# A change to a kernel

A Trainium2 kernel in raw Bass. Each change is traced through the code before it is run; then its result is given, and at the end why.

## The kernel

This version passes the check below. Parts that the changes do not touch are left out, as marked.

~~~python
import numpy as np
import concourse.bass as bass
from concourse import mybir
from contextlib import ExitStack
def gnn_stack_kernel(nc, x_in, adj, k1, b1, g1, be1, k2, b2, g2, be2,
                     w_l1, a_l1, a2_0, a2_1, a2_2, a2_3, w_l3, a_l3, out):
    fp32, i32 = mybir.dt.float32, mybir.dt.int32
    fp16, bf16, u8 = mybir.dt.float16, mybir.dt.bfloat16, mybir.dt.uint8
    ALU = mybir.AluOpType
    ACT = mybir.ActivationFunctionType
    AXX = mybir.AxisListType.X
    P = 128
    B, N, D = x_in.shape
    T = N // P
# ... lines 15 to 18 left out
    NT = B * T
    LN_EPS, BN_EPS, SLOPE = 1e-5, 1e-3, 0.2
# ... lines 21 to 28 left out
    with ctx:
# ... lines 30 to 41 left out
        ident = sb("ident", [P, P])
        ones = sb("ones", [P, P])
        k1_sb = sb("k1_sb", [P, C0])
        k2_sb = sb("k2_sb", [P, O2, P])
        b1_sb, g1_sb, be1_sb = sb("b1_sb", [P, O2]), sb("g1_sb", [P, O2]), sb("be1_sb", [P, O2])
        b2_sb, g2_sb, be2_sb = sb("b2_sb", [P, 1]), sb("g2_sb", [P, 1]), sb("be2_sb", [P, 1])
        mhalf = sb("mhalf", [P, T])
        ident_bf = sb("ident_bf", [P, P], bf16)
        k1T = sb("k1T", [P, O2, P])
        deg_all, sq_all = sb("deg_all", [P, NT]), sb("sq_all", [P, NT])
        rdeg_all = sb("rdeg_all", [P, NT])
        g_acc = sb("g_acc", [P, P + 1])
        k12, c_rep = sb("k12", [P, P]), sb("c_rep", [P, P])
        mean1, rstd_1, scale1, shift1 = (sb(n, [P, O2]) for n in ("mean1", "rstd_1", "scale1", "shift1"))
        stats_2 = sb("stats_2", [P, B * CH, 6])
        r_top = sb("r_top", [P, B])
        rec_top = sb("rec_top", [P, 3, T])
        spread = sb("spread", [P, O2])
        bound_B = sb("bound_B", [P, 1])
        norm_W = sb("norm_W", [P, 1])
        ps = ctx.enter_context(nc.psum_tensor("ps", [P, 8, HALF], fp32))
        weights_in = sem("weights_in")
        ident_zero, ident_ready = sem("ident_zero"), sem("ident_ready")
        wT_made, wT_kept, reps_made = sem("wT_made"), sem("wT_kept"), sem("reps_made")
        v_made, k1T_made = sem("v_made"), sem("k1T_made")
        store_ctx = ctx.enter_context(ExitStack())
        def pair(k):
            return ps[:, 2 * k:2 * k + 2, :].rearrange("p a b -> p (a b)")
        loads0 = [(k1_sb[:, :], k1), (k2_sb[:, :, :], k2.rearrange("(o p) d -> p o d", p=P)),
                  (b1_sb[:, :], b1.rearrange("(o p) -> p o", p=P)), (g1_sb[:, :], g1.rearrange("(o p) -> p o", p=P)),
                  (be1_sb[:, :], be1.rearrange("(o p) -> p o", p=P)),
                  (b2_sb[:, :], b2.rearrange("(p o) -> p o", o=1)), (g2_sb[:, :], g2.rearrange("(p o) -> p o", o=1)),
                  (be2_sb[:, :], be2.rearrange("(p o) -> p o", o=1))]
        with nc.allow_non_contiguous_dma("small weight vectors"), nc.Block() as block:
            @block.sync
            def _(sp):
                for dst, src in loads0:
                    sp.dma_start(dst, src).then_inc(weights_in, 16)
            @block.gpsimd
            def _(pool):
                pool.memset(ident[:, :], 0.0).then_inc(ident_zero, 1)
                pool.memset(mhalf[:, :], -0.5)
                pool.wait_ge(ident_zero, 1)
                pool.affine_select(out=ident[:, :], in_=ident[:, :], compare_op=ALU.not_equal, fill=1.0,
                                   base=0, pattern=[[-1, P]], channel_multiplier=1).then_inc(ident_ready, 1)
            @block.tensor
            def _(pe):
                pe.wait_ge(weights_in, 16 * len(loads0))
                pe.wait_ge(ident_ready, 1)
                for o in range(O2):
                    last = nc.tensor.transpose(ps[:, o, 0:P], k1_sb[:, o * P:o * P + P], ident[:, :])
                last.then_inc(k1T_made, 1)
            @block.vector
            def _(dve):
                dve.memset(ones[:, :], 1.0)
                dve.wait_ge(ident_ready, 1)
                nc.vector.tensor_copy(ident_bf[:, :], ident[:, :])
                dve.wait_ge(k1T_made, 1)
                for o in range(O2):
                    nc.vector.tensor_copy(k1T[:, o, :], ps[:, o, 0:P])
        whT_dram = nc.dram_tensor("whT_scratch", (B, P, N), fp32).ap()
        maskT_dram = nc.dram_tensor("maskT_scratch", (B, P, T, N), bf16).ap()
        pTf_dram = nc.dram_tensor("pTf_scratch", (B, P, N), fp32).ap()
        NT = B * T
        RSCALE = 1024.0
        ROW_MAX = 6e4
        X0W = 2 * P + 1
        GW = P + 1
        maskT = sb("maskT", [P, B, T, N], u8, store_ctx)
        NA = 4
        with ExitStack() as a_ctx:
            def sba(name, shape, dt=fp32):
                return sb(name, shape, dt, a_ctx)
            adj_r = sba("adj_r", [P, NA, N], i32)
            adj_b = sba("adj_b", [P, 2, T, N], bf16)
            xa = sba("xa", [P, T, P])
            x0 = sba("x0", [P, 2, T, X0W], fp16)
# ... lines 119 to 134 stand in the diff
                def _(sp):
                    def graph(b, first):
                        if not first:
                            sp.wait_ge(a_h, b)
                        sp.dma_start(xa[:, :, :], x_v[b]).then_inc(a_x_in, 16)
                        for r in range(T):
                            if not (first and r < NA):
                                sp.wait_ge(a_adj_used, b * T + r - NA + 1)
                            sp.dma_start(adj_r[:, r % NA, :], adj[b, r * P:r * P + P, :]).then_inc(a_adj_in[r % NA], 16)
                    graph(0, True)
                    with sp.Fori(1, B) as b:
                        graph(b, False)
                @block.gpsimd
                def _(pool):
                    with pool.Fori(0, B) as b:
                        pool.wait_ge(a_var, b + 1)
                        pool.tensor_tensor(rs_a[:, :], rs_a[:, :], mhalf[:, :], ALU.pow).then_inc(a_rstd, 1)
                @block.vector
                def _(dve):
                    def head(b, par, c):
                        if c == 0:
                            dve.wait_ge(a_x_in, b * 16 + 16)
                            for t in range(T):
                                nc.vector.bn_stats(st_a[:, t, :], xa[:, t, :])
                            dve.drain()
                            for t in range(T):
# ... lines 161 to 207 stand in the diff
                        head(0, 0, c)
                    graph(0, 0, True, False)
                    with dve.Fori(0, B // 2 - 1) as k:
                        graph(k * 2 + 1, 1, False, False)
# ... lines 212 to 246 stand in the diff
                                pe.wait_ge(a_kept, n - 1)
                            for r in range(T):
# ... lines 249 to 272 stand in the diff
            eg, cov, m_row = sbm("eg", [P, GW]), sbm("cov", [P, P]), sbm("m_row", [1, P])
            z, sk2, shr = sbm("z", [P, C0]), sbm("sk2", [P, O2, P]), sbm("shr", [P, O2, P])
            var_1, inv_var = sbm("var_1", [P, O2]), sbm("inv_var", [P, O2])
            (m_eg, m_row_made, m_row_kept, m_mm, m_cov, m_u, m_z, m_var_made, m_var, m_rstd, m_scaled, m_k12) = (stage_sem(n) for n in (
                "m_eg", "m_row_made", "m_row_kept", "m_mm", "m_cov", "m_u", "m_z", "m_var_made", "m_var", "m_rstd", "m_scaled", "m_k12"))
            with nc.Block() as block:
                @block.gpsimd
                def _(pool):
                    pool.wait_ge(m_var, 1)
                    pool.tensor_tensor(rstd_1[:, :], var_1[:, :], mhalf[:, 0:O2], ALU.pow).then_inc(m_rstd, 1)
                @block.tensor
                def _(pe):
                    pe.wait_ge(m_eg, 1)
                    nc.tensor.transpose(ps[0:1, 0, 0:P], eg[:, P:GW], ident[:, :]).then_inc(m_row_made, 1)
                    pe.wait_ge(m_row_kept, 1)
                    nc.tensor.matmul(ps[:, 1, 0:P], m_row[0:1, :], m_row[0:1, :], start=True, stop=True).then_inc(m_mm, 1)
                    pe.wait_ge(m_cov, 1)
                    nc.tensor.matmul(ps[:, 2, 0:C0], cov[:, :], k1_sb[:, :], start=True, stop=True).then_inc(m_u, 1)
                    pe.wait_ge(m_z, 1)
                    for o in range(O2):
                        nc.tensor.matmul(ps[:, 3, o:o + 1], z[:, o * P:o * P + P], ones[:, 0:1], start=True, stop=True)
                        last = nc.tensor.matmul(ps[:, 3, O2 + o:O2 + o + 1], k1_sb[:, o * P:o * P + P], eg[:, P:GW],
                                                start=True, stop=True)
                    last.then_inc(m_var_made, 1)
                    pe.wait_ge(m_scaled, 1)
                    for o in range(O2):
                        nc.tensor.matmul(ps[:, 4, 0:P], k1T[:, o, :], sk2[:, o, :], start=(o == 0), stop=(o == O2 - 1))
                    for o in range(O2):
                        last = nc.tensor.matmul(ps[:, 5, 0:P], shr[:, o, :], k2_sb[:, o, :], start=(o == 0), stop=(o == O2 - 1))
                    last.then_inc(m_k12, 1)
                @block.vector
                def _(dve):
                    nc.vector.tensor_scalar(eg[:, :], g_acc[:, :], 1.0 / (B * N), None, ALU.mult).then_inc(m_eg, 1)
                    dve.wait_ge(m_row_made, 1)
                    nc.vector.tensor_copy(m_row[:, :], ps[0:1, 0, 0:P]).then_inc(m_row_kept, 1)
                    dve.wait_ge(m_mm, 1)
                    nc.vector.tensor_tensor(cov[:, :], eg[:, 0:P], ps[:, 1, 0:P], ALU.subtract).then_inc(m_cov, 1)
                    dve.wait_ge(m_u, 1)
                    nc.vector.tensor_tensor(z[:, :], k1_sb[:, :], ps[:, 2, 0:C0], ALU.mult).then_inc(m_z, 1)
                    dve.wait_ge(m_var_made, 1)
                    nc.vector.tensor_scalar(var_1[:, :], ps[:, 3, 0:O2], 0.0, BN_EPS, ALU.max, ALU.add).then_inc(m_var, 1)
                    nc.vector.tensor_copy(spread[:, :], ps[:, 3, O2:2 * O2])
                    dve.drain()
                    nc.vector.tensor_tensor(spread[:, :], spread[:, :], spread[:, :], ALU.mult)
                    nc.vector.reciprocal(inv_var[:, :], var_1[:, :])
                    dve.drain()
                    nc.vector.tensor_tensor(spread[:, :], spread[:, :], inv_var[:, :], ALU.mult)
                    nc.vector.tensor_tensor(mean1[:, :], b1_sb[:, :], ps[:, 3, O2:2 * O2], ALU.add)
                    dve.drain()
                    nc.vector.tensor_tensor(shift1[:, :], b1_sb[:, :], mean1[:, :], ALU.subtract)
                    dve.wait_ge(m_rstd, 1)
                    nc.vector.tensor_tensor(scale1[:, :], rstd_1[:, :], g1_sb[:, :], ALU.mult)
                    dve.drain()
                    nc.vector.tensor_tensor(shift1[:, :], shift1[:, :], scale1[:, :], ALU.mult)
                    dve.drain()
                    nc.vector.tensor_tensor(shift1[:, :], shift1[:, :], be1_sb[:, :], ALU.add)
                    dve.drain()
                    for o in range(O2):
                        nc.vector.tensor_scalar(sk2[:, o, :], k2_sb[:, o, :], scale1[:, o:o + 1], None, ALU.mult)
                        last = nc.vector.tensor_scalar(shr[:, o, :], ones[:, :], shift1[:, o:o + 1], None, ALU.mult)
                    last.then_inc(m_scaled, 1)
                    dve.wait_ge(m_k12, 1)
                    nc.vector.tensor_copy(k12[:, :], ps[:, 4, 0:P])
                    nc.vector.tensor_copy(c_rep[:, :], ps[:, 5, 0:P])
        with ExitStack() as b_ctx:
            def sbb(name, shape, dt=fp32):
                return sb(name, shape, dt, b_ctx)
            whT_b = sbb("whT_b", [P, 2, N])
            mask_b = sbb("mask_b", [P, 2, T, N], bf16)
            row = sbb("row", [P, T, P])
            rdg_b = sbb("rdg_b", [P, T])
            row_hi, row_lo = sbb("row_hi", [P, 2, T, P], fp16), sbb("row_lo", [P, 2, T, P], fp16)
            pT_b = sbb("pT_b", [P, 2, N])
            b_whT_in = [stage_sem(f"b_whT_in{k}") for k in range(2)]
            b_mask_out = [stage_sem(f"b_mask_out{k}") for k in range(2)]
            b_pT_out = [stage_sem(f"b_pT_out{k}") for k in range(2)]
# ... lines 349 to 354 left out
            with nc.Block() as block:
                @block.sync
                def _(sp):
                    def load(b, par, fresh):
                        if not fresh:
                            sp.wait_ge(b_row_made, b - 1)
                        sp.dma_start(whT_b[:, par, :], whT_dram[bass.ds(b, 1)].rearrange("a p n -> (a p) n")).then_inc(b_whT_in[par], 16)
                    def save(b, par):
                        sp.wait_ge(b_mask, (b + 1) * MC)
                        sp.dma_start(maskT_dram[bass.ds(b, 1)].rearrange("a p t n -> (a p) t n"), mask_b[:, par, :, :]).then_inc(b_mask_out[par], 16)
                        sp.wait_ge(b_pT, b + 1)
                        sp.dma_start(pTf_dram[bass.ds(b, 1)].rearrange("a p n -> (a p) n"), pT_b[:, par, :]).then_inc(b_pT_out[par], 16)
                    load(0, 0, True)
                    load(1, 1, True)
                    with sp.Fori(0, B // 2 - 1) as k:
# ... lines 370 to 378 left out
                def _(dve):
                    def graph(b, par, fresh):
                        dve.drain()
                        nc.vector.tensor_copy(rdg_b[:, :], rdeg_all[:, bass.ds(b * T, T)])
                        dve.wait_ge(b_row_made, b + 1)
                        nc.vector.tensor_tensor(row[:, :, :], psR.rearrange("p (t d) -> p t d", t=T),
                                                c_rep[:, :].unsqueeze(1).to_broadcast([P, T, P]), ALU.add)
                        dve.drain()
                        nc.vector.tensor_scalar(rdg_b[:, :], rdg_b[:, :], RSCALE, None, ALU.mult)
                        dve.drain()
                        nc.vector.tensor_tensor(row[:, :, :], row[:, :, :],
                                                rdg_b[:, :].unsqueeze(2).to_broadcast([P, T, P]), ALU.mult)
                        dve.drain()
                        nc.vector.tensor_reduce(r_top[:, bass.ds(b, 1)], row[:, :, :].rearrange("p t d -> p (t d)"), AXX, ALU.max,
                                                apply_absolute_value=True)
                        dve.drain()
                        nc.vector.tensor_scalar(row[:, :, :], row[:, :, :], ROW_MAX, -ROW_MAX, ALU.min, ALU.max).then_inc(b_row, 1)
                        dve.wait_ge(b_hi, b + 1)
                        nc.vector.tensor_tensor(row_lo[:, par, :, :], row[:, :, :], row_hi[:, par, :, :], ALU.subtract).then_inc(b_lo, 1)
                    def stats(b, par):
                        dve.wait_ge(b_pT, b + 1)
                        for c in range(CH):
                            last = nc.vector.bn_stats(stats_2[:, bass.ds(b * CH + c, 1), :].rearrange("p a s -> p (a s)"),
                                                      pT_b[:, par, c * HALF:(c + 1) * HALF])
                        last.then_inc(b_stats, 1)
                    graph(0, 0, True)
                    graph(1, 1, True)
                    with dve.Fori(0, B // 2 - 1) as k:
                        for par in range(2):
                            stats(k * 2 + par, par)
                            graph(k * 2 + 2 + par, par, False)
# ... lines 410 to 412 left out
                def _(act):
                    def widen(b, par, m):
                        nc.scalar.copy(mask_b[:, par, m * TC:(m + 1) * TC, :],
                                       maskT[:, bass.ds(b, 1), m * TC:(m + 1) * TC, :].rearrange("p a t n -> p (a t) n")).then_inc(b_mask, 1)
                    def graph(b, par, k, fresh):
                        if not fresh:
                            act.wait_ge(b_mask_out[par], k * 16)
                            act.wait_ge(b_p_made, b - 1)
                        for m in range(MC // 2):
                            widen(b, par, m)
                        act.wait_ge(b_row, b + 1)
                        nc.scalar.copy(row_hi[:, par, :, :], row[:, :, :]).then_inc(b_hi, 1)
                        for m in range(MC // 2, MC):
                            widen(b, par, m)
                    def people(b, par, k, fresh):
# ... lines 428 to 431 left out
                        nc.scalar.activation(pT_b[:, par, :], psP[par], ACT.Identity, bias=b2_sb[:, 0:1],
                                             scale=1.0 / RSCALE).then_inc(b_pT, 1)
                    graph(0, 0, 0, True)
                    graph(1, 1, 0, True)
                    people(0, 0, 0, True)
                    graph(2, 0, 1, False)
                    people(1, 1, 0, True)
                    graph(3, 1, 1, False)
                    with act.Fori(1, B // 2 - 1) as k:
                        for par in range(2):
                            people(k * 2 + par, par, k, False)
                            graph(k * 2 + 2 + par, par, k + 1, False)
# ... lines 444 to 446 left out
                def _(pe):
# ... lines 448 to 473 left out
                    with pe.Fori(1, B // 2 - 1) as k:
# ... lines 475 to 491 left out
        with nc.allow_non_contiguous_dma("small weight vectors"), nc.Block() as block:
# ... lines 493 to 497 left out
            def _(pe):
                pe.wait_ge(weights_in, 16 * (len(loads0) + len(loads1)))
                nc.tensor.transpose(ps[:, 0, 0:P], w1_sb[:, :], ident[:, :])
                nc.tensor.transpose(ps[:, 1, 0:P], w3_sb[:, :], ident[:, :]).then_inc(wT_made, 1)
# ... lines 502 to 521 left out
        STEEP = 2.0 ** 64
# ... lines 523 to 526 left out
        with ExitStack() as c_ctx:
# ... lines 528 to 582 left out
                S["B", n] = csem(f"B_{n}")
            S["B", "ring"] = [csem(f"B_ring{k}") for k in range(4)]
# ... lines 585 to 591 left out
            with nc.Block() as block:
# ... lines 593 to 597 left out
                def _(pe):
                    nc.tensor.transpose(ps[0:1, 0, 0:P], a2_sb[:, 0:1], ident[:, :]).then_inc(c_arow_made, 1)
# ... lines 600 to 604 left out
                def _(dve):
# ... lines 606 to 617 left out
                    nc.vector.tensor_scalar(pen_id[:, :], ident[:, :], PEN, None, ALU.mult)
# ... lines 619 to 645 left out
                    nc.vector.tensor_tensor(sh_2[:, :], be2_sb[:, :], sh_2[:, :], ALU.subtract)
            with nc.Block() as block:
                @block.sync
                def _(sp):
                    def load_mask(x, ring_x, slots, used, b, j):
                        if not (isinstance(b, int) and b == 0 and j < slots):
                            sp.wait_ge(used, b * T + j - slots + 1)
                        sp.dma_start(ring_x[:, j % slots, :], maskT_dram[bass.ds(b, 1), :, j, :].rearrange("a p n -> (a p) n")) \
                            .then_inc(S[x, "ring"][j % slots], 16)
                    def load_q(b):
                        if not (isinstance(b, int) and b == 0):
                            sp.wait_ge(S["A", "qT_made"], b)
                        sp.dma_start(qT[:, :], pTf_dram[bass.ds(b, 1)].rearrange("a p n -> (a p) n")).then_inc(S["A", "q_in"], 16)
                    def run(i, hasC, hasB, hasA, next_q):
                        if hasA:
                            if not isinstance(i, int) or i > 0:
                                sp.wait_ge(S["A", "done"], i)
                            sp.dma_start(xA[:, :, :], x_v[bass.ds(i, 1)].rearrange("a p t d -> (a p) t d")).then_inc(S["A", "x_in"], 16)
# ... lines 664 to 675 left out
                        if hasC:
                            sp.wait_ge(S["C", "done"], i - 1)
                            sp.dma_start(out_v[bass.ds(i - 2, 1)].rearrange("a p t d -> (a p) t d"), xC[:, :, :]).then_inc(S["C", "out"], 16)
# ... lines 679 to 692 left out
                    with sp.Fori(2, B - 1) as i:
# ... lines 694 to 699 left out
                def _(pool):
# ... lines 701 to 712 left out
                    with pool.Fori(2, B) as i:
# ... lines 714 to 716 left out
                def _(dve):
# ... lines 718 to 734 left out
                    def normed(x, b, src, dst, relu):
                        dve.wait_ge(S[x, "rstd"], b + 1)
                        for t in range(T):
                            last = nc.vector.tensor_scalar(dst[:, t, 0:P], src[:, t, :], mv_c[x][:, t, 0:1], rs_c[x][:, t:t + 1],
                                                           ALU.subtract, ALU.mult)
                        if relu:
                            dve.drain()
                            last = nc.vector.tensor_scalar(dst[:, :, 0:P], dst[:, :, 0:P], 0.0, None, ALU.max)
                        last.then_inc(S[x, "h"], 1)
# ... lines 744 to 746 left out
                    def exponents(x, b, slot):
# ... lines 748 to 751 left out
                        nc.vector.tensor_scalar(te[:, :], cols[:, :, 0], top[:, 0:1], None, ALU.subtract)
# ... lines 753 to 767 left out
                    def low(x, b, k):
                        dve.wait_ge(S[x, "hi"], 2 * b + k + 1)
                        nc.vector.tensor_tensor(fac[x][:, k, :, PW:XW], prod[:, k, :, :], fac[x][:, k, :, 0:PW],
                                                ALU.subtract).then_inc(S[x, "fac"], 1)
# ... lines 772 to 776 left out
                    def make_neg(x, b, j):
                        dve.wait_ge(S[x, "pos"], b * T + j + 1)
                        nc.vector.tensor_tensor(masks[x][:, 1, j, :], ring[x][:, j % MR, :], masks[x][:, 0, j, :],
                                                ALU.subtract).then_inc(S[x, "mask"], 1)
# ... lines 781 to 784 left out
                    def quotients():
# ... lines 786 to 790 left out
                        nc.vector.reciprocal(rec[:, :], rec[:, :])
                        dve.drain()
                    def off_tile(b, j):
                        dve.wait_ge(S["B", "ring"][j % 4], (b * (T // 4) + j // 4 + 1) * 16)
                        nc.vector.tensor_scalar(off[:, j % 4, :], off[:, j % 4, :], 1.0, 0.0, ALU.subtract, ALU.min).then_inc(S["B", "off"], 1)
# ... lines 796 to 799 left out
                    def run(i, hasC, hasB, hasA):
# ... lines 801 to 815 left out
                        if hasB:
                            normed("B", i - 1, xB, hV, True)
# ... lines 818 to 826 left out
                        if hasA:
                            normed("A", i, xA, hN, False)
                        if hasC:
                            gather("C", i - 2, 4, 0)
                        if hasB:
                            dve.wait_ge(S["B", "hi"], i)
                            nc.vector.tensor_tensor(g_lo[:, :], hTB[:, :], g_hi[:, :], ALU.subtract)
                            dve.wait_ge(S["B", "ahi"], i)
                            nc.vector.tensor_tensor(ag_lo[:, :], ahB[:, :], ag_hi[:, :], ALU.subtract).then_inc(S["B", "lo"], 1)
# ... lines 836 to 894 left out
                        for c in range(T):
# ... lines 896 to 899 left out
                            if hasB:
                                dve.wait_ge(S["B", "tile"], (i - 1) * T + c + 1)
                                nc.vector.tensor_scalar(recB[:, c:c + 1], Q_SLOTS[c % 2][:, 0, P:PW], TINY, None, ALU.max)
                                dve.drain()
                                nc.vector.reciprocal(recB[:, c:c + 1], recB[:, c:c + 1])
# ... lines 905 to 918 left out
                        if hasB:
                            normed("C", i - 1, xC, hN, False)
# ... lines 921 to 948 left out
                    with dve.Fori(2, B) as i:
# ... lines 950 to 953 left out
                def _(act):
                    def up(x, b, c, q, before):
# ... lines 956 to 958 left out
                        elif before:
                            act.wait_ge(S[before[0], "agg"], (before[1] + 1) * T + c - 1)
                        nc.scalar.mul(up_part[:, c % 2, :], Q_SLOTS[q][:, 0, 0:XW], ex[x][:, 2, c:c + 1]).then_inc(S[x, "up"], 1)
                    def relu_hT(x, b, slot):
                        act.wait_ge(S[x, "hT_made"], b + 1)
                        nc.scalar.activation(hT[:, :], P_SLOTS[slot], ACT.Relu).then_inc(S[x, "hT"], 1)
# ... lines 965 to 969 left out
                    def indicate(x, b, j):
# ... lines 971 to 975 left out
                                act.wait_ge(S["B", "tile"], (b + 1) * T)
                        nc.scalar.activation(masks[x][:, 0, j, :], s_row[x][:, :], ACT.Relu, bias=steep_t[x][:, j:j + 1],
                                             scale=STEEP).then_inc(S[x, "ind"], 1)
# ... lines 979 to 984 left out
                    def score_exps(b, j):
# ... lines 986 to 988 left out
                        nc.scalar.activation(lk[:, j % 2, :], P_SLOTS[j % 2], ACT.Exp, scale=1.0 - SLOPE)
                        nc.scalar.activation(wts[:, j, :], P_SLOTS[j % 2], ACT.Exp, bias=shiftB[:, 0:1],
                                             scale=SLOPE).then_inc(S["B", "exps"], 1)
                    def run(i, hasC, hasB, hasA):
                        for c in range(T):
                            if hasC:
                                up("C", i - 2, c, c % 2, ("A", i - 1) if hasB and hasA or not isinstance(i, int) or i == B else ("C", i - 3))
                            if c == 3 and hasB:
# ... lines 997 to 1000 left out
                                nc.scalar.mul(ahB[:, :], hTB[:, :], a2_use[:, 0:1]).then_inc(S["B", "ah"], 1)
# ... lines 1002 to 1060 left out
                    with act.Fori(2, B) as i:
# ... lines 1062 to 1065 left out
                def _(pe):
# ... lines 1067 to 1082 left out
                    def turn_h(x, b, src, slot, used):
                        take(free_p, slot, S[x, used], b + 1)
                        pe.wait_ge(S[x, "h"], b + 1)
                        for t in range(T):
                            last = nc.tensor.transpose(P_SLOTS[slot][:, t * P:t * P + P], src[:, t, 0:P], ident[:, :])
# ... lines 1088 to 1138 left out
                        last.then_inc(S["B", "tile"], 1)
                    def run(i, hasC, hasB, hasA):
                        for c in range(T):
                            if hasC:
                                attend("C", i - 2, c, c % 2)
                            if c == 1 and hasA:
                                take(free_p, 1, S["A", "x1"], i + 1)
                                pe.wait_ge(S["A", "q"], i + 1)
                                for t in range(T):
                                    last = nc.tensor.transpose(P_SLOTS[1][:, t * P:t * P + P], qT[:, t * P:t * P + P], ident[:, :])
# ... lines 1149 to 1184 left out
                    with pe.Fori(2, B) as i:
# ... lines 1186 to 1198 left out
        with nc.Block() as block:
            @block.vector
            def _(dve):
                nc.vector.tensor_tensor(apart[:, :], sq_all[:, :], deg_all[:, :], ALU.subtract)
# ... lines 1203 to 1255 left out
        def any_norm_dve(dve, count):
# ... lines 1257 to 1264 left out
            for t in range(T):
                nc.vector.tensor_scalar(cen[:, t, :], xg[:, t, :], lmv[:, t, 0:1], lrs[:, t:t + 1], ALU.subtract, ALU.mult)
            dve.drain()
            nc.vector.tensor_scalar(hg[:, :, :], cen[:, :, :], 0.0, None, ALU.max).then_inc(h_ready, 1)
        with nc.allow_non_contiguous_dma("column blocks of adj"), nc.Block() as block:
            @block.sync
            def _(sp):
                with sp.If(sp.value_load(redo[0:1, 0:1]) != 0):
                    with sp.Fori(0, B) as b:
                        sp.wait_ge(y_saved, b * T * 16 + 16)
                        sp.dma_start(xg[:, :, :], x_v[b]).then_inc(x_loaded, 16)
                        with sp.Fori(0, T) as t:
                            n = b * T + t
                            sp.wait_ge(y_saved, n * 16 + 16)
                            sp.dma_start(adj_i[:, :].rearrange("p (t c) -> p t c", t=T),
                                         adj_cols[b, :, :, bass.ts(t, P)]).then_inc(adj_loaded, 16)
                            sp.wait_ge(w_ready, n + 1)
                            sp.dma_start(w_dram[b, bass.ts(t, P), :], pro[:, :]).then_inc(w_saved, 16)
# ... lines 1283 to 1288 left out
            def _(pool):
                with pool.If(pool.value_load(redo[0:1, 0:1]) != 0):
                    pool.memset(nmax[:, :], 0.0).then_inc(y_saved, 16)
                    with pool.Fori(0, B) as b:
# ... lines 1293 to 1296 left out
            def _(dve):
                with dve.If(dve.value_load(redo[0:1, 0:1]) != 0):
                    with dve.Fori(0, B) as b:
                        dve.wait_ge(x_loaded, b * 16 + 16)
                        any_norm_dve(dve, b + 1)
                        with dve.Fori(0, T) as t:
# ... lines 1303 to 1310 left out
                            nc.vector.tensor_scalar(sco[:, :], msk[:, :], 1.0, NEG_SOFT, ALU.subtract, ALU.mult)
# ... lines 1312 to 1316 left out
                            nc.vector.reciprocal(rinv[:, :], rsum[:, :])
# ... lines 1318 to 1324 left out
                            for o in range(O2):
                                last = nc.vector.bn_stats(stats1[:, o, bass.ds(n, 1), :].rearrange("p a s -> p (a s)"),
# ... lines 1327 to 1330 left out
            def _(act):
                with act.If(act.value_load(redo[0:1, 0:1]) != 0):
                    with act.Fori(0, B) as b:
                        with act.Fori(0, T) as t:
                            n = b * T + t
                            act.wait_ge(logits_ready, n + 1)
                            nc.scalar.activation(pro[:, :], sco[:, :], ACT.Exp, bias=nmax[:, 0:1],
                                                 accum_out=rsum[:, 0:1]).then_inc(exp_ready, 1)
# ... lines 1339 to 1344 left out
            def _(pe):
                with pe.If(pe.value_load(redo[0:1, 0:1]) != 0):
                    with pe.Fori(0, B) as b:
                        with pe.Fori(0, T) as t:
                            n = b * T + t
                            pe.wait_ge(adj_real, n + 1)
                            for r in range(T):
                                last = nc.tensor.transpose(pair(0)[:, r * P:r * P + P], tmp[:, r * P:r * P + P], ident[:, :])
                            last.then_inc(adjT_made, 1)
                            pe.wait_ge(w_ready, n + 1)
                            for r in range(T):
                                last = nc.tensor.transpose(pair(1)[:, r * P:r * P + P], pro[:, r * P:r * P + P], ident[:, :])
# ... lines 1357 to 1369 left out
        with nc.Block() as block:
            @block.sync
            def _(sp):
                with sp.If(sp.value_load(redo[0:1, 0:1]) != 0):
                    with sp.Fori(0, B) as b:
                        sp.wait_ge(pT_saved, b * 16 + 16)
                        sp.dma_start(w_all[:, :, :], w_dram[b].rearrange("(t p) r -> p t r", p=P)).then_inc(w_in, 16)
                        with sp.Fori(0, T) as t:
# ... lines 1378 to 1392 left out
            def _(dve):
                with dve.If(dve.value_load(redo[0:1, 0:1]) != 0):
# ... lines 1395 to 1400 left out
                    with dve.Fori(0, B) as b:
                        with dve.Fori(0, T) as t:
# ... lines 1403 to 1405 left out
                            for o in range(O2):
                                nc.vector.tensor_scalar(yn[:, o, :], yT[:, o, :], mv1[:, o, 0:1], sc1[:, o:o + 1],
                                                        ALU.subtract, ALU.mult)
# ... lines 1409 to 1416 left out
                        for c in range(CH):
                            last = nc.vector.bn_stats(stats2[:, bass.ds(b * CH + c, 1), :].rearrange("p a s -> p (a s)"),
# ... lines 1419 to 1423 left out
            def _(act):
                with act.If(act.value_load(redo[0:1, 0:1]) != 0):
                    with act.Fori(0, B) as b:
                        with act.Fori(0, T) as t:
                            n = b * T + t
                            act.wait_ge(rk_made, n + 2)
                            nc.scalar.copy(RK[:, bass.ds(t, 1), :].rearrange("p a d -> p (a d)"), ps[:, 0, 0:P]).then_inc(rk_ready, 1)
                act.end_ifs()
            @block.tensor
            def _(pe):
                with pe.If(pe.value_load(redo[0:1, 0:1]) != 0):
                    with pe.Fori(0, B) as b:
                        with pe.Fori(0, T) as t:
# ... lines 1437 to 1456 left out
        with nc.Block() as block:
            @block.sync
            def _(sp):
                with sp.If(sp.value_load(redo[0:1, 0:1]) != 0):
                    with sp.Fori(0, B) as b:
# ... lines 1462 to 1464 left out
                        for layer in range(LAYERS):
                            with sp.Fori(0, T) as t:
                                n = (b * LAYERS + layer) * T + t
                                sp.wait_ge(tile_done, n + 1)
                                sp.dma_start(adj_i[:, :], adj[b, bass.ts(t, P), :]).then_inc(row_loaded, 16)
# ... lines 1470 to 1474 left out
            def _(pool):
                with pool.If(pool.value_load(redo[0:1, 0:1]) != 0):
# ... lines 1477 to 1480 left out
                    with pool.Fori(0, B * LAYERS) as m:
# ... lines 1482 to 1484 left out
            def norm_dve(dve, count):
# ... lines 1486 to 1493 left out
                for t in range(T):
                    nc.vector.tensor_scalar(cen[:, t, :], xg[:, t, :], lmv[:, t, 0:1], lrs[:, t:t + 1],
                                            ALU.subtract, ALU.mult)
# ... lines 1497 to 1499 left out
            def _(dve):
                with dve.If(dve.value_load(redo[0:1, 0:1]) != 0):
# ... lines 1502 to 1506 left out
                    with dve.Fori(0, B) as b:
                        dve.drain()
                        dve.wait_ge(g_loaded, b * 32 + 32)
                        nc.vector.tensor_scalar(pT[:, :], pT[:, :], mv2[:, 0, 0:1], sc2[:, 0:1], ALU.subtract, ALU.mult)
# ... lines 1511 to 1514 left out
                        for layer in range(LAYERS):
# ... lines 1516 to 1520 left out
                            with dve.Fori(0, T) as t:
# ... lines 1522 to 1524 left out
                                if layer == 1:
                                    dve.memset(sco[:, :], 0.0)
                                    nc.vector.memset(msk[:, :], 0.0)
                                    nc.vector.tensor_copy(si[:, :], Sc[:, bass.ds(t, 1)]).then_inc(row_real, 1)
# ... lines 1529 to 1539 left out
                                else:
                                    nc.vector.tensor_copy(si[:, :], Sc[:, bass.ds(t, 1)])
# ... lines 1542 to 1550 left out
                                nc.vector.tensor_scalar(tmp[:, :], msk[:, :], 1.0, NEG_BIG, ALU.subtract, ALU.mult)
# ... lines 1552 to 1556 left out
                                nc.vector.reciprocal(rinv[:, :], rsum[:, :])
# ... lines 1558 to 1564 left out
                                xt = xg[:, bass.ds(t, 1), :].rearrange("p a d -> p (a d)")
# ... lines 1566 to 1578 left out
            def _(act):
                with act.If(act.value_load(redo[0:1, 0:1]) != 0):
                    with act.Fori(0, B) as b:
                        for layer in range(LAYERS):
# ... lines 1583 to 1593 left out
                            with act.Fori(0, T) as t:
                                n = m * T + t
                                if layer == 1:
                                    act.wait_ge(row_real, b * T + t + 1)
                                    for k in range(4):
                                        last = nc.scalar.mul(ah[:, k, :], hT[:, bass.ts(t, P)], a2_sb[:, k:k + 1])
# ... lines 1600 to 1606 left out
                                nc.scalar.activation(pro[:, :], sco[:, :], ACT.Exp, bias=nmax[:, 0:1],
                                                     accum_out=rsum[:, 0:1]).then_inc(ex_ready, 1)
# ... lines 1609 to 1615 left out
            def _(pe):
                with pe.If(pe.value_load(redo[0:1, 0:1]) != 0):
                    with pe.Fori(0, B) as b:
                        pe.wait_ge(q_ready, b + 1)
                        for t in range(T):
                            last = nc.tensor.transpose(pair(0)[:, t * P:t * P + P], pT[:, t * P:t * P + P], ident[:, :])
                        last.then_inc(qT_made, 1)
                        for layer in range(LAYERS):
                            m = b * LAYERS + layer
                            pe.wait_ge(hn_ready, m + 1)
                            for t in range(T):
                                last = nc.tensor.transpose(pair(0)[:, t * P:t * P + P], hg[:, t, :], ident[:, :])
# ... lines 1628 to 1639 left out
                            with pe.Fori(0, T) as t:
# ... lines 1641 to 1649 left out
                                for r in range(T):
                                    last = nc.tensor.transpose(pair(0)[:, r * P:r * P + P], pro[:, r * P:r * P + P], ident[:, :])
# ... lines 1652 to 1675 left out
~~~

## The check

Each version is built for the chip and then run in the instruction-level simulator with its race detector on. The run must end, and the outputs must be finite and agree with the reference within bounds. A version can fail by a data race, a semaphore race, a deadlock, NaN or inf, wrong values, a read of memory that it has not written, or a refusal by the build. The simulator fills memory that was never written with NaN and refuses most reads of bytes that still belong to an earlier tile. The race detector takes semaphore waits and drains, with what follows from them, as order. Queue order serves between TensorE's matmuls and transposes, except in the row-tile case below; on another engine it does not order a compute instruction's write after an earlier compute instruction's read, whatever the distance. It also counts as data races, when nothing orders them, two engines on one PSUM bank and 32-partition quadrant, reads included; two matmuls from different row tiles of one tiling mode into one bank and quadrant; and two Pool instructions in which different Q7 cores both read or both write the same 16 partitions, the cores being counted from each operand's start partition. A wait on an engine's compute instruction covers its earlier compute instructions. Most reads of SBUF or PSUM bytes last written under another tensor's name are refused, padding included.

## Change 1, to the kernel above

~~~diff
--- before.py
+++ after.py
@@ -119,16 +119,18 @@
             whn = sba("whn", [P, T, GW])
             whT_s = sba("whT_s", [P, N])
             st_a, mv_a, rs_a = sba("st_a", [P, T, 6]), sba("mv_a", [P, T, 2]), sba("rs_a", [P, T])
-            tmp_a = sba("tmp_a", [P, 2, P])
+            sf_a = sba("sf_a", [P, T])
             dga, dgm, rdg = sba("dga", [P, T]), sba("dgm", [P, T]), sba("rdg", [P, T])
             a_adj_in = [stage_sem(f"a_adj_in{k}") for k in range(NA)]
-            (a_x_in, a_adj_used, a_var, a_rstd, a_h, a_turned, a_kept, a_wh_made, a_deg, a_tmp,
+            (a_x_in, a_adj_used, a_var, a_rstd, a_h, a_turned, a_kept, a_wh_made, a_deg, a_shift, a_norm,
              a_wh, a_sums_made, a_gram_kept, a_whT_kept, a_whT_out) = (stage_sem(n) for n in (
-                "a_x_in", "a_adj_used", "a_var", "a_rstd", "a_h", "a_turned", "a_kept", "a_wh_made", "a_deg", "a_tmp",
+                "a_x_in", "a_adj_used", "a_var", "a_rstd", "a_h", "a_turned", "a_kept", "a_wh_made", "a_deg", "a_shift", "a_norm",
                 "a_wh", "a_sums_made", "a_gram_kept", "a_whT_kept", "a_whT_out"))
             psT = [ps[:, k, :].bitcast(bf16) for k in range(2)]
-            psW = [ps[:, 2 + k, :] for k in range(2)]
-            psG = ps[:, 4, 0:GW]
+            NW = 2
+            LAG = 3
+            psW = [ps[:, 2 + k, :] for k in range(NW)]
+            psG = [ps[:, 4 + k, 0:GW] for k in range(2)]
             psWT = ps[:, 6:8, :].rearrange("p a b -> p (a b)")
             with nc.Block() as block:
                 @block.sync
@@ -161,47 +163,40 @@
                                 nc.vector.bn_aggr(mv_a[:, t, :], st_a[:, t, :])
                             dve.drain()
                             nc.vector.tensor_scalar(rs_a[:, :], mv_a[:, :, 1], LN_EPS, None, ALU.add).then_inc(a_var, 1)
-                        if c == 3:
+                        if c == 2:
                             dve.wait_ge(a_rstd, b + 1)
-                            for t in range(T):
-                                nc.vector.tensor_scalar(xa[:, t, :], xa[:, t, :], mv_a[:, t, 0:1], rs_a[:, t:t + 1],
-                                                        ALU.subtract, ALU.mult)
-                        if c == 4:
-                            nc.vector.tensor_scalar(xa[:, :, :], xa[:, :, :], 0.0, None, ALU.max)
-                        if c == 5:
+                            nc.vector.scalar_tensor_tensor(sf_a[:, :], mv_a[:, :, 0], -1.0, rs_a[:, :], ALU.mult,
+                                                           ALU.mult).then_inc(a_shift, 1)
+                        if c == 6:
+                            dve.wait_ge(a_norm, b + 1)
                             nc.vector.tensor_copy(x0[:, par, :, 0:P], xa[:, :, :])
                         dve.wait_ge(a_adj_in[c % NA], (b * (T // NA) + c // NA + 1) * 16)
                         nc.vector.tensor_copy(adj_b[:, par, c, :], adj_r[:, c % NA, :]).then_inc(a_adj_used, 1)
                         dve.drain()
-                        if c == T - 1:
-                            nc.vector.tensor_tensor(x0[:, par, :, P:2 * P], xa[:, :, :], x0[:, par, :, 0:P],
+                        if c == 6:
+                            nc.vector.tensor_tensor(x0[:, par, :, GW:X0W], xa[:, :, :], x0[:, par, :, 0:P],
                                                     ALU.subtract).then_inc(a_h, 1)
-                    def tail(b, c, first):
-                        n = b * T + c
-                        q = psW[c % 2]
-                        dve.wait_ge(a_wh_made, n + 1)
-                        nc.vector.tensor_scalar(dgm[:, c:c + 1], q[:, 2 * P:2 * P + 1], 1.0, None, ALU.max)
-                        nc.vector.tensor_copy(dga[:, c:c + 1], q[:, 2 * P:2 * P + 1])
-                        dve.drain()
-                        nc.vector.reciprocal(rdg[:, c:c + 1], dgm[:, c:c + 1]).then_inc(a_deg, 1)
-                        if c == 0 and not first:
+                    def tail(b, par, c, first):
+                        q = psW[c % NW]
+                        dve.wait_ge(a_wh_made, b * T + c + 1)
+                        nc.vector.tensor_scalar(dgm[:, c:c + 1], q[:, P:GW], 1.0, None, ALU.max)
+                        dve.drain()
+                        nc.vector.reciprocal(rdg[:, c:c + 1], dgm[:, c:c + 1])
+                        nc.vector.tensor_copy(dga[:, c:c + 1], q[:, P:GW]).then_inc(a_deg, 1)
+                        if c == 3 and not first:
                             dve.wait_ge(a_sums_made, b)
-                        dve.wait_ge(a_tmp, n + 1)
-                        nc.vector.scalar_tensor_tensor(whn[:, c, 0:P], q[:, P:2 * P], rdg[:, c:c + 1], tmp_a[:, c % 2, :],
-                                                       ALU.mult, ALU.add).then_inc(a_wh, 1)
-                        if c == 1 and not first:
-                            nc.vector.tensor_tensor(g_acc[:, :], g_acc[:, :], psG, ALU.add).then_inc(a_gram_kept, 1)
+                            nc.vector.tensor_tensor(g_acc[:, :], g_acc[:, :], psG[1 - par], ALU.add).then_inc(a_gram_kept, 1)
                     def graph(b, par, first, last):
                         for c in range(T):
-                            tail(b, c, first)
+                            tail(b, par, c, first)
                             if not last:
                                 head(b + 1, 1 - par, c)
                         dve.drain()
                         nc.vector.tensor_copy(rdeg_all[:, bass.ds(b * T, T)], rdg[:, :])
                         nc.vector.tensor_copy(deg_all[:, bass.ds(b * T, T)], dga[:, :])
                         dve.drain()
-                    nc.vector.memset(g_acc[:, :], 0.0)
                     nc.vector.memset(whn[:, :, :], 1.0)
+                    nc.vector.memset(g_acc[:, :], 0.0).then_inc(a_gram_kept, 1)
                     nc.vector.memset(x0[:, :, :, :], 1.0)
                     dve.drain()
                     for c in range(T):
@@ -212,35 +207,60 @@
                         graph(k * 2 + 2, 0, False, False)
                     graph(B - 1, 1, False, True)
                     dve.wait_ge(a_sums_made, B)
-                    nc.vector.tensor_tensor(g_acc[:, :], g_acc[:, :], psG, ALU.add).then_inc(a_gram_kept, 1)
+                    nc.vector.tensor_tensor(g_acc[:, :], g_acc[:, :], psG[1], ALU.add).then_inc(a_gram_kept, 1)
                 @block.scalar
                 def _(act):
-                    def graph(b, first):
-                        for c in range(T):
-                            n = b * T + c
-                            act.wait_ge(a_turned, n + 1)
-                            nc.scalar.activation(maskT[:, bass.ds(b, 1), c, :].rearrange("p a r -> p (a r)"), psT[c % 2], ACT.Square,
-                                                 accum_out=sq_all[:, bass.ds(n, 1)]).then_inc(a_kept, 1)
-                            act.wait_ge(a_deg, n + 1)
-                            nc.scalar.mul(tmp_a[:, c % 2, :], psW[c % 2][:, 0:P], rdg[:, c:c + 1]).then_inc(a_tmp, 1)
+                    def normed(b, t0, t1):
+                        if t0 == 0:
+                            act.wait_ge(a_shift, b + 1)
+                        for t in range(t0, t1):
+                            last = nc.scalar.activation(xa[:, t, :], xa[:, t, :], ACT.Relu, bias=sf_a[:, t:t + 1], scale=rs_a[:, t:t + 1])
+                        if t1 == T:
+                            last.then_inc(a_norm, 1)
+                    def divide(b, c):
+                        act.wait_ge(a_deg, b * T + c + 1)
+                        nc.scalar.mul(whn[:, c, 0:P], psW[c % NW][:, 0:P], rdg[:, c:c + 1]).then_inc(a_wh, 1)
+                    def keep_whT(b, first):
                         act.wait_ge(a_sums_made, b + 1)
                         if not first:
                             act.wait_ge(a_whT_out, b * 16)
                         nc.scalar.copy(whT_s[:, :], psWT).then_inc(a_whT_kept, 1)
                         act.wait_ge(a_whT_kept, b + 1)
                         act.dma_start(whT_dram[bass.ds(b, 1)].rearrange("a p n -> (a p) n"), whT_s[:, :]).then_inc(a_whT_out, 16)
-                    graph(0, True)
-                    with act.Fori(1, B) as b:
-                        graph(b, False)
+                    def graph(b, first, second, last):
+                        for c in range(T):
+                            n = b * T + c
+                            act.wait_ge(a_turned, n + 1)
+                            nc.scalar.activation(maskT[:, bass.ds(b, 1), c, :].rearrange("p a r -> p (a r)"), psT[c % 2], ACT.Square,
+                                                 accum_out=sq_all[:, bass.ds(n, 1)]).then_inc(a_kept, 1)
+                            if c > 0:
+                                divide(b, c - 1)
+                            elif not first:
+                                divide(b - 1, T - 1)
+                            if c == LAG and not first:
+                                keep_whT(b - 1, second)
+                            if 3 < c < 6 and not last:
+                                normed(b + 1, (c - 4) * (T // 2), (c - 3) * (T // 2))
+                    normed(0, 0, T)
+                    graph(0, True, False, False)
+                    graph(1, False, True, False)
+                    with act.Fori(2, B - 1) as b:
+                        graph(b, False, False, False)
+                    graph(B - 1, False, False, True)
+                    divide(B - 1, T - 1)
+                    keep_whT(B - 1, False)
                     act.wait_ge(a_whT_out, B * 16)
                 @block.tensor
                 def _(pe):
-                    def sums(b, c):
+                    def sums(b, par, c):
                         pe.wait_ge(a_wh, b * T + c + 1)
-                        nc.tensor.matmul(psG, whn[:, c, 0:P], whn[:, c, :], start=(c == 0), stop=(c == T - 1))
-                        return nc.tensor.transpose(psWT[:, c * P:c * P + P], whn[:, c, 0:P], ident[:, :])
+                        nc.tensor.matmul(psG[par], whn[:, c, 0:P], whn[:, c, :], start=(c == 0), stop=(c == T - 1))
+                        last = nc.tensor.transpose(psWT[:, c * P:c * P + P], whn[:, c, 0:P], ident[:, :])
+                        if c == T - 1:
+                            last.then_inc(a_sums_made, 1)
                     def graph(b, par, first):
                         pe.wait_ge(a_h, b + 1)
+                        pe.wait_ge(a_adj_used, (b + 1) * T)
                         for c in range(T):
                             n = b * T + c
                             if not (first and c < 2):
@@ -249,24 +269,34 @@
                                 last = nc.tensor.transpose(psT[c % 2][:, r * P:r * P + P], adj_b[:, par, r, c * P:c * P + P],
                                                            ident_bf[:, :])
                             last.then_inc(a_turned, 1)
-                            if not (first and c < 2):
-                                pe.wait_ge(a_wh, n - 1)
+                            if not (first and c < NW):
+                                pe.wait_ge(a_wh, n - NW + 1)
+                            q = psW[c % NW]
                             for r in range(T):
-                                last = nc.tensor.matmul(psW[c % 2][:, 0:X0W], adj_b[:, par, r, c * P:c * P + P], x0[:, par, r, :],
-                                                        start=(r == 0), stop=(r == T - 1))
+                                adj_rc = adj_b[:, par, r, c * P:c * P + P]
+                                h1, h2 = x0[:, par, r, 0:GW], x0[:, par, r, GW:X0W]
+                                if r < T - 1:
+                                    nc.tensor.matmul(q[:, 0:GW], adj_rc, h1, start=(r == 0), stop=False)
+                                    nc.tensor.matmul(q[:, 0:P], adj_rc, h2, start=False, stop=False)
+                                else:
+                                    nc.tensor.matmul(q[:, 0:P], adj_rc, h2, start=False, stop=False)
+                                    last = nc.tensor.matmul(q[:, 0:GW], adj_rc, h1, start=False, stop=True)
                             last.then_inc(a_wh_made, 1)
-                            if c == 2 and not first:
-                                pe.wait_ge(a_gram_kept, b)
-                                pe.wait_ge(a_whT_kept, b)
-                            if c >= 2:
-                                sums(b, c - 2)
-                        sums(b, T - 2)
-                        sums(b, T - 1).then_inc(a_sums_made, 1)
+                            if c == LAG:
+                                pe.wait_ge(a_gram_kept, b if not first else 1)
+                                if not first:
+                                    pe.wait_ge(a_whT_kept, b)
+                            if c >= LAG:
+                                sums(b, par, c - LAG)
+                            elif not first:
+                                sums(b - 1, 1 - par, c - LAG + T)
                     graph(0, 0, True)
                     with pe.Fori(0, B // 2 - 1) as k:
                         graph(k * 2 + 1, 1, False)
                         graph(k * 2 + 2, 0, False)
                     graph(B - 1, 1, False)
+                    for c in range(T - LAG, T):
+                        sums(B - 1, 1, c)
         with ExitStack() as m_ctx:
             def sbm(name, shape, dt=fp32):
                 return sb(name, shape, dt, m_ctx)
~~~

### Trace

1. The hunks, in order.
 - Buffers: `tmp_a` goes and `sf_a [P, T]` comes; semaphore `a_tmp` goes and `a_shift`, `a_norm` come. `psW` stays in banks 2 and 3 (NW=2), `psG` becomes a pair in banks 4 and 5, and LAG=3.
 - DVE `head`: the norm leaves DVE. At c==2 it makes `sf_a`; at c==6 it waits `a_norm`, makes the hi part of `x0`, then lo in columns 129..256, and increments `a_h`.
 - DVE `tail`: degree is read from column 128; the g_acc add moves to c==3 and reads `psG[1 - par]`. The g_acc memset now increments `a_gram_kept`.
 - ACT: `normed`, `divide` one tile late, `keep_whT` one graph late.
 - PE: hi and lo accumulate into one 129-column output; `sums` runs three tiles late, across graphs; there is a new wait on `a_adj_used`.

2. Shapes. `psT` is one 2 KiB bank viewed as bf16, 1024 columns, filled by T transposes of 128, and `psWT` is 1024 fp32 over banks 6 and 7. T=8 fits both, and the literals c==6 and `3 < c < 6` fit T=8: `normed` gets (0,4) at c=4 and (4,8) at c=5. SBUF shrinks: 1024 bytes out per partition, 32 in.

3. `x0` contents. X0W=257, GW=129. The memset writes 1.0 everywhere; hi goes to 0:128, lo to 129:257, so column 128 stays 1. h1 is hi plus ones, h2 is lo, both inside the written range. Lo starts at byte 258 of a row, a multiple of fp16's 2 bytes, which the Trainium skill accepts as operand alignment.

4. Accumulation in `q`. At r=0, h1 has start=True over 0:129 and clears the bank's bits; h2 then adds on 0:128, whose bits are set. Rounds 1..6 add; at r=7 h2 adds, then h1 stops. Column 128 receives eight h1 contributions, the degree. The sum is adj.T·(hi+lo), equal to the former two halves added. No other group uses banks 2 or 3 in between. `psG` stays open across these, but in banks 4/5.

5. Norm arithmetic. `scalar_tensor_tensor` gives (mean·-1)·rstd, and ACT computes Relu(rstd·x + shift), the same as subtract, multiply, max apart from rounding. Bias and scale are [P,1] pointer operands, which ACTIVATE takes.

6. Does ACT read `rs_a` and `sf_a` in order? Pool writes rstd, DVE waits `a_rstd`, then increments `a_shift`; ACT waits `a_shift` at b+1. The next writers, DVE head c==0 (`rs_a`) and c==2 (`sf_a`), come after the DVE wait `a_norm` b+1 of the previous graph's c==6. The in-place ACT write of `xa` follows the bn_stats reads through `a_shift`. The second half of `normed` has no wait of its own, but the first half's wait preceded it on ACT.

7. Reload of `xa`: SP waits `a_h`, incremented on the lo subtract, which is the last DVE reader and follows `a_norm`. The hi copy precedes the subtract with `dve.drain()` between. Covered.

8. `a_h` now fires at c==6, before tile 7 of `adj_b` is copied. Could PE read that tile too soon? `pe.wait_ge(a_adj_used, (b + 1) * T)` requires 8 copies for b=0, 16 for b=1. Overwriting `x0[par]` and `adj_b[par]` at head(b) comes after tail(b-1, c) waited `a_wh_made`, later than every PE read of graph b-2.

9. Reuse of `psW`. Tile n overwrites tile n-2's bank; PE waits `a_wh` ≥ n-1, so divide(n-2) is complete. That divide waited `a_deg`, which rides on the `dga` copy, the last DVE read of the bank. DVE and ACT reads of the bank are therefore ordered too. `rdg` is produced before that copy, so the wait covers it. Rewriting `rdg[:, c]` next graph comes after a matmul that itself waited for the old divide.

10. `whn`. divide(b+1, c) overwrites what sums(b, c) reads. For c≤4 sums ran in graph b. For c=5,6,7 it runs in graph b+1 at c=0,1,2, before the matmul of tile 5 whose `a_wh_made` leads to `a_deg`. Matmuls complete in program order, so these reads are done. The ones column is memset before any of this.

11. `psG` and counts. Memset gives `a_gram_kept`=1. Graph 0 at c=3 waits 1; graph 1 waits 1 and writes bank 5, unused so far. tail(1,3) waits `a_sums_made` 1, adds bank 4, count 2. Graph 2 at c=3 waits 2 before writing bank 4. In general tail(b,3) makes b+1, which graph b+1 waits for. While DVE reads bank 1-par, PE writes only the other one. The end waits `a_sums_made` B and adds `psG[1]`, right for odd B-1. DVE's g_acc updates have drains between them.

12. `psWT`. `a_sums_made` reaches b at graph b, c=2. ACT keeps it at its c=3; PE waits `a_whT_kept` b before sums(b,0). keep_whT(0) omits the DMA wait; keep_whT(1) waits 16, and keep_whT(B-1) waits (B-1)·16. One store is in flight at a time, so no count is shared.

13. Deadlock, graph 1. PE c=0 needs `a_wh` 7, from divide(0,6) at ACT graph 0 c=7. PE c=0 then does sums(0,5), needing 6. PE c=1 needs `a_wh` 8, from divide(0,7) at ACT c=0, after `a_turned` 9, already issued. PE c=2 finishes sums(0,7). PE c=3 issues transposes and matmuls before waiting on `a_whT_kept` 1, so ACT c=3 gets `a_turned` 12, does divide(1,2) and keeps.
 DVE tail(1,3) needs `a_wh_made` 12, already issued, and `a_sums_made` 1.

14. Is there a cycle through the norm? ACT c=4 does divide(b,3) first, then waits `a_shift` b+2, made by head(b+1,2), which follows tail(b,2). That head needs x of b+1, loaded after `a_h` b+1, already given in the preceding graph. DVE at head(b+1,6) waits `a_norm` b+2, given at ACT c=5 after divide(b,4), needing tail(b,4), already past. PE c=5 needs only divide(b,3). No back edge.
 In the prologue, normed(0,0,8) needs head(0,2) only. At the end ACT does divide(B-1,7) and keep_whT while PE does sums 5..7: PE waits `a_wh`, ACT waits `a_sums_made` B, acyclic.

15. Loop coverage: ACT runs 0, 1, 2..B-2, B-1; DVE and PE run 0, 1..B-2, B-1. The last ACT graph skips `normed`, matching DVE's missing head. `stage_sem` is left out; one name is added net.

16. Weighing. No ordering gap, wrong count or illegal operand was found. The riskiest new access is ACT's late divide into `whn` against the lagged `sums` of the previous graph, closed by `dve.wait_ge(a_wh_made, b * T + c + 1)` through `a_deg`, with PE's completion order. The forecast is that it passes.

Verdict before the run: it passes the check (chance of passing: 90 in 100).

### Result

The version passed the check.

## Why change 1 passed

A near version failed with a data race:

~~~text
PsumBankConflict: PSUM bank conflict (core 0): DVE READ(ps) and the earlier PE WRITE(ps) both use PSUM bank 2, partitions 0-31, and nothing orders them: the earlier instruction is PE instruction #46 and engine DVE is only synchronized with PE instructions through #26.
Prior Instruction I-1004 :  PE Matmult out=[dt.float32@ps_set+1280:[[4096, 128], [1, 128]]] in=[dt.float16@x0_set+1414:[[4112, 128], [1, 128]], dt.bfloat16@adj_b_set+5248:[[16384, 128], [1, 128]]] start_tensor_calc=False stop_tensor_calc=False tile_size=(128, 128) tile_position=(0, 0) 
[cut]
~~~

From that version to this one:

~~~diff
--- before.py
+++ after.py
@@ -128,7 +128,7 @@
                 "a_wh", "a_sums_made", "a_gram_kept", "a_whT_kept", "a_whT_out"))
             psT = [ps[:, k, :].bitcast(bf16) for k in range(2)]
-            NW = 4
+            NW = 2
             LAG = 3
-            psW = [ps[:, 2 + k // 2, (k % 2) * 256:(k % 2) * 256 + 256] for k in range(NW)]
+            psW = [ps[:, 2 + k, :] for k in range(NW)]
             psG = [ps[:, 4 + k, 0:GW] for k in range(2)]
             psWT = ps[:, 6:8, :].rearrange("p a b -> p (a b)")
~~~

The easiest place to break is PE writing a `psW` bank while DVE or ACT still reads it, because ACT's divide now comes one tile late. `psW = [ps[:, 2 + k, :] for k in range(NW)]` with `NW = 2` gives each slot its own bank. PE refills a slot only after `pe.wait_ge(a_wh, n - NW + 1)`, that is `a_wh` ≥ n-1, so divide(n-2) is done. That divide waited `a_deg`, which rides on the `dga` copy, DVE's last read of the slot. DVE and ACT reads are both covered.

The near version put slots 0 and 1 in bank 2 (columns 0 and 256). Its PE wait covered only tile n-4, and the first four tiles of the first graph had no such wait, so PE could write tile 1 while DVE read tile 0 in the same bank. The message fits: PE wrote `ps_set+1280`, which is 1024 + 256 fp32, bank 2 column 256, slot 1, while DVE read bank 2 synchronized with PE only through #26. DVE's operand is cut, so a read of slot 0 is likely, not printed.

The rule is in the message and the skill's PSUM page: two engines on one bank and quadrant collide, even at disjoint columns, reads included.

The trace in hindsight. Step 9 decided it: PE waits for divide(n-2), and through `a_deg` for DVE's reads, before it refills the bank; step 1 placed the two slots in banks 2 and 3. Recounted, steps 10, 11, 12 and 13 hold: `a_gram_kept` is 1 after the memset and 2 after tail(1,3), and sums 5, 6 and 7 of a graph run at c=0, 1, 2 of the next. Step 2 takes T=8 from the form of the code, since the shapes are left out; the literals agree with it. The pass settles the deadlock question of steps 13 and 14 and the drains around g_acc for the simulator. It settles nothing about the chip, which was not run.

To carry over. When PSUM output slots are re-cut, map each slot to its bank and check that the writer's wait covers the other engines' reads of every slot in that bank, not only of the slot being refilled.
